# A change to a kernel

A Trainium2 kernel in raw Bass. Each change is traced through the code before it is run; then its result is given, and at the end why.

## The inputs

From the reference program:

~~~python
kernel_name = 'mk_decoder_preln_d2_seqx_r8_ee9d0e'
~~~

The reference program's inputs, by name, type and shape:

~~~text
x: float32 [2, 512, 128]
ctx_1024: float32 [2, 154, 128]
mask_BxSxS2_bk1: bool [2, 512, 154]
L0_attn_w_qkv: float32 [384, 128]
L0_attn_w_proj: float32 [128, 128]
L0_attn_q_norm_w: float32 [8]
L0_attn_k_norm_w: float32 [8]
L0_xattn_Wq: float32 [128, 1024]
L0_xattn_Wk: float32 [128, 1024]
L0_xattn_Wv: float32 [128, 1024]
L0_xattn_Wo: float32 [1024, 128]
L0_xattn_bo: float32 [128]
L0_ffn_ln1_w: float32 [128]
L0_ffn_c_attn_w: float32 [128, 384]
L0_ffn_c_proj_w: float32 [128, 128]
L0_ffn_ln2_w: float32 [128]
L0_ffn_router_w: float32 [128, 8]
L0_ffn_w1: float32 [128, 2048]
L0_ffn_w2: float32 [2048, 128]
L1_xattn_Wq: float32 [128, 128]
L1_xattn_bq: float32 [128]
L1_xattn_Wk: float32 [128, 128]
L1_xattn_bk: float32 [128]
L1_xattn_Wv: float32 [128, 128]
L1_xattn_bv: float32 [128]
L1_ffn_rw1: float32 [128, 128]
L1_ffn_rb1: float32 [128]
L1_ffn_rw2: float32 [128, 8]
L1_ffn_rb2: float32 [8]
L1_ffn_we1: float32 [8, 128, 512]
L1_ffn_be1: float32 [8, 512]
L1_ffn_we2: float32 [8, 512, 128]
L1_ffn_be2: float32 [8, 128]
~~~

## The kernel

This version passes the check below. Parts that the changes do not touch are left out, as marked.

~~~python
from contextlib import ExitStack
import concourse.bass as bass
from concourse import mybir
P = 128
NB = 2
NT = 4
TOK = NT * P
CTX = 154
REM = CTX - P
RP = 32
HC = CTX // 2
H = 16
HD = 8
XD = 64
XC = H * XD // P
NP = H // 2
TERM = 6
SLOT = 64
E = 8
# ... lines 20 to 36 left out
def decoder(nc, a, out):
    with ExitStack() as ctx:
# ... lines 39 to 41 left out
        def sem(name):
            if name not in sems:
                sems[name] = ctx.enter_context(nc.semaphore(name))
            return sems[name]
        bank = [ctx.enter_context(nc.psum_tensor(f"bank{i}", [P, 512], FP)) for i in range(8)]
# ... lines 47 to 90 left out
        qk = sb("qk", [P, 2, NT * H, HD])
        rest = sb("rest", [P, 2, NT * H, HD])
        sq, rope_b = rest, rest
        rms_v = sb("rms_v", [P, 2 * NT * H])
        rms_l = sb("rms_l", [P, 2 * NT * H])
        rms_0 = sb("rms_0", [P, 2 * NT * H])
# ... lines 97 to 100 left out
        qs, ks = (slots[:, i, :].rearrange("p (n c) -> p n c", c=SLOT) for i in range(2))
        v9 = sb("v9", [P, NT, H, 32])
        o_quad = sb("o_quad", [P, TOK])
# ... lines 104 to 108 left out
        rsum = sb("rsum", [P, NT, 4])
        o_tok = sb("o_tok", [P, NT, P])
# ... lines 111 to 144 left out
        def tiles(b):
            return slice(NT * b, NT * b + NT)
        loads = [
# ... lines 148 to 153 left out
            ("qk_w", qk_w[:, 1, :], a["kn"].to_broadcast([P, HD])),
# ... lines 155 to 157 left out
            ("rows", rows[:, 0, :], a["bo"].to_broadcast([P, P])),
            ("rows", rows[:, 1, :], a["ln1"].to_broadcast([P, P])),
            ("rows", rows[:, 2, :], a["ln2"].to_broadcast([P, P])),
            ("rows", rows[:, 3, :], a["bv"].to_broadcast([P, P])),
# ... lines 162 to 172 left out
            ("l1r", rb2[:], a["rb2"].to_broadcast([P, E])),
# ... lines 174 to 178 left out
        for g, _, _ in loads:
            group_size[g] = group_size.get(g, 0) + 16
        def loaded(eng, group):
            eng.wait_ge(sem(f"load_{group}"), group_size[group])
        x_stored = sem("x_stored")
        z_ready = sem("z_ready")
        x_added = sem("x_added")
        zT_full = sem("zT_full")
        zT_ready = sem("zT_ready")
        setup = sem("setup")
        log_in, log_out = sem("log_in"), sem("log_out")
        zeroed = sem("zeroed")
        pre_full, pre_done = sem("pre_full"), sem("pre_done")
        qkv_bank = [bank[i] for i in (1, 2, 3, 0)]
# ... lines 193 to 196 left out
        def _(sp):
            for group, dst, src in loads:
                if group == "moe1":
                    sp.wait_ge(x_added, 4)
                sp.dma_start(dst, src).then_inc(sem(f"load_{group}"), 16)
            out_v = out.rearrange("b (t p) c -> p (b t) c", p=P)
            for b in range(NB):
                sp.wait_ge(x_added, 12 + b + 1)
                sp.dma_start(out_v[:, tiles(b), :], x[:, tiles(b), :]).then_inc(x_stored, 16)
            sp.wait_ge(x_stored, 16 * NB)
        @block.tensor
        def _(pe):
            mm, tr = nc.tensor.matmul, nc.tensor.transpose
            def context(part):
                some = CONTEXT_PARTS[part]
                for i in some:
                    if i >= 4:
                        pe.wait_ge(pre_done, i - 3)
                    o = context_bank(i)
                    kind, b, c = CONTEXT[i]
                    at = b * CTX
                    by_head = wv_x.rearrange("p (c h d) -> p c h d", h=2, d=XD)
                    if kind == "keys":
                        loaded(pe, "ctx")
                        loaded(pe, "wk_x")
                        last = mm(o[:, 0:CTX], wk_x[:, c * P:c * P + P], ctxT[:, at:at + CTX],
                                  start=True, stop=True)
                    elif kind == "values":
                        loaded(pe, "wv_x")
                        last = mm(o[:], ctxT[:, at:at + P], wv_x[:, 512 * c:512 * c + 512],
                                  start=True, stop=True)
                    elif kind == "rest":
                        for h in range(2):
                            last = mm(o[RP * h:RP * h + REM, :], ctxT[:, at + P:at + CTX], by_head[:, :, h, :],
                                      start=True, stop=True)
                    elif kind == "keys1":
                        loaded(pe, "l1kv")
                        last = mm(o[:, 0:CTX], wq_l1[:, 1, :], ctxT[:, at:at + CTX], start=True, stop=True)
                    else:
                        last = mm(o[0:HC, 0:P], ctxT[:, at + c * HC:at + c * HC + HC], wq_l1[:, 2, :],
                                  start=True, stop=True)
                    last.then_inc(pre_full, 1)
            def turn_z(s, b):
                pe.wait_ge(z_ready, 2 * s + b + 1)
                for t in range(NT):
                    last = tr(bank[0][:, t * P:t * P + P], z[:, NT * b + t, :], ident)
                last.then_inc(zT_full, 1)
            def transpose_z(s, b):
                turn_z(s, b)
                pe.wait_ge(zT_ready, zt_index(s, b) + 1)
            def project_qkv(s, b):
                n = 0 if s == 0 else 1
                S = lambda name: sem(f"a{s}_{name}")
                pe.wait_ge(zT_ready, zt_index(s, b) + 1)
                loaded(pe, "att0" if s == 0 else "att2")
                if b == 1:
                    pe.wait_ge(S("max_done"), 8 * NP)
                for t in range(NT):
                    mm(qkv_bank[t][:, 0:3 * P], zT[:, b, t * P:t * P + P], w_qkv[n][:],
                       start=True, stop=True).then_inc(S("qkv_full"), 1)
            def causal_attention(s, b):
                n = 0 if s == 0 else 1
                S = lambda name: sem(f"a{s}_{name}")
                if b == 0:
                    if s == 2:
                        pe.wait_ge(x_added, 2 * s)
# ... lines 263 to 269 stand in the diff
                    pe.wait_ge(pre_done, len(CONTEXT))
                    pe.wait_ge(setup, 1)
                    pe.wait_ge(zeroed, 2)
                def turn_qk(u):
                    g = NP * b + u
                    if u == 0:
                        pe.wait_ge(S("parts_ready"), 3 * (b + 1))
                    elif u < 3:
                        pe.wait_ge(S("qk_turned"), g)
                    else:
                        pe.wait_ge(S("qm_turned"), g - 1)
                    for j, src in enumerate((qs, ks)):
                        for t in range(NT):
                            at, to = t * H + 2 * u, j * TOK + t * P
                            last = tr(bank[0][:].bitcast(BF)[:, to:to + P],
                                      src[:, at:at + 2, :].rearrange("p h c -> p (h c)"), ident_bf[:])
                    last.then_inc(S("qk_full"), 1)
                def turn_qm(u):
                    g = NP * b + u
                    pe.wait_ge(S("max_ready"), g + 1)
                    pe.wait_ge(S("qk_turned"), NP * b + min(max(u + 2, 3), NP))
                    for t in range(NT):
                        at = t * H + 2 * u
                        last = tr(bank[0][:].bitcast(BF)[:, t * P:t * P + P],
                                  qs[:, at:at + 2, :].rearrange("p h c -> p (h c)"), ident_bf[:])
                    last.then_inc(S("qm_full"), 1)
                def raw_scores(u, some):
                    g = NP * b + u
# ... lines 298 to 307 left out
                def scores(u, c):
                    g = NP * b + u
# ... lines 310 to 313 left out
                    for j, at in CHUNKS[c % 3]:
                        k0, w = (1 + c // 3) * TOK + j * P, (NT - j) * P
                        mm(o[:, at:at + w], qkT[:, g % 3, k0:k0 + P], qmT[:, g % 2, j * P:TOK],
                           start=True, stop=False)
                        last = mm(o[:, at:at + P], ident_bf[:], causalT_bf[:], start=False, stop=True)
                    last.then_inc(S("scores_full"), 1)
                def values(u, j):
                    g = NP * b + u
                    if j == 0:
                        if u % 2 == 0 and u:
                            pe.wait_ge(S("o_done"), g // 2)
                        if u == 0 and b:
                            pe.wait_ge(x_added, 2 * s + b)
                        pe.wait_ge(S("pT_ready"), 6 * (g + 1))
                    w = (NT - j) * P
                    for hh in range(2):
                        quarter = 32 * (2 * (u % 2) + hh)
                        last = mm(bank[7][quarter:quarter + 32, j * P:TOK], v9[:, j, 2 * u + hh, :],
                                  pT[:, g % 2, hh, PT_AT[j]:PT_AT[j] + w], start=(j == 0), stop=(j == NT - 1))
                    if j == NT - 1:
                        last.then_inc(S("o_full"), 1)
                def turn_outputs(u):
                    pe.wait_ge(S("quad_ready"), (NP * b + u + 1) // 2)
                    for t in range(NT):
                        last = tr(bank[7][:, t * P:t * P + P], o_quad[:, t * P:t * P + P], ident)
                    last.then_inc(S("quad_full"), 1)
                turn_qk(0)
                raw_scores(0, range(3))
                turn_qk(1)
                raw_scores(0, range(3, 8))
                turn_qk(2)
                raw_scores(1, range(2))
                turn_qm(0)
# ... lines 347 to 352 stand in the diff
                        if u + 1 < NP and c < 4:
                            raw_scores(u + 1, (4 + c,))
                        if u + 2 < NP and c >= 3:
                            raw_scores(u + 2, (c - 3,))
                        if u >= 2 and u % 2 and c == 1:
                            turn_outputs(u - 2)
                        if u:
                            for j in value_steps[c]:
# ... lines 361 to 374 stand in the diff
                pe.wait_ge(S("o_done"), NP // 2 * (b + 1))
                for t in range(NT):
                    last = tr(bank[4][:, t * P:t * P + P], o_tok[:, t, :], ident)
                last.then_inc(S("oT_full"), 1)
                loaded(pe, "proj0" if s == 0 else "att2")
                pe.wait_ge(S("oT_ready"), b + 1)
                for t in range(NT):
                    last = mm(bank[7][:, t * P:t * P + P], oT[:, t * P:t * P + P], w_proj[n][:],
                              start=True, stop=True)
                last.then_inc(S("proj_full"), 1)
            def cross_attention(b):
                S = lambda name: sem(f"x_{name}")
                transpose_z(1, b)
                loaded(pe, "wq_x")
                pe.wait_ge(x_added, 2 + b)
# ... lines 390 to 406 left out
                def transposes(i):
# ... lines 408 to 415 left out
                    for hh in range(2):
                        at = (2 * (g % 2) + hh) * P
                        last = tr(o[:, at:at + P], xp[:, g % 4, hh, 0:P], ident)
# ... lines 419 to 422 left out
                def values(c, part):
# ... lines 424 to 431 left out
                    else:
                        pe.wait_ge(S("rT_ready"), g + 1)
                        mm(bank[7][:], vr[:, b, c, :], xrT[:, g % 2, :], start=False, stop=True,
                           skip_group_check=True).then_inc(S("o_full"), 1)
# ... lines 436 to 452 left out
            def experts(s):
                n, fc = (0, F0) if s == 3 else (1, F1)
                S = lambda name: sem(f"m{s}_{name}")
# ... lines 456 to 459 left out
                def logits(b):
# ... lines 461 to 464 left out
                    src, w = (zT[:, b, :], router) if s == 3 else (rT, rw2)
                    for t in range(NT):
                        last = mm(bank[1][:, t * E:t * E + E], src[:, t * P:t * P + P], w[:],
# ... lines 468 to 494 left out
                def second_bias(b):
# ... lines 496 to 498 left out
                    else:
                        pe.wait_ge(x_added, 2 * s + b)
# ... lines 501 to 504 left out
                pe.wait_ge(x_added, 2 * s)
# ... lines 506 to 526 left out
            def divergence_attention():
                S = lambda name: sem(f"d_{name}")
                pe.wait_ge(x_added, 8)
# ... lines 530 to 555 left out
                for b in range(NB):
# ... lines 557 to 561 left out
                    last.then_inc(S("o_full"), 1)
            def cross_attention_1():
                S = lambda name: sem(f"c_{name}")
                for b in range(NB):
                    transpose_z(5, b)
                    pe.wait_ge(x_added, 8 + b + 1)
# ... lines 568 to 582 left out
                for b in range(NB):
# ... lines 584 to 590 left out
                    last.then_inc(S("o_full"), 1)
            context(0)
            pe.wait_ge(pre_done, CONTEXT_PARTS[1][0])
            loaded(pe, "con")
            for b in range(NB):
                causal_attention(0, b)
            for b in range(NB):
                cross_attention(b)
            for b in range(NB):
                causal_attention(2, b)
# ... lines 601 to 605 left out
        def _(act):
            af = nc.scalar.activation
            own = sem("act_own")
            own_n = [0]
            def link(ins):
                own_n[0] += 1
                ins.then_inc(own, 1)
                act.wait_ge(own, own_n[0])
# ... lines 614 to 616 left out
            def layer_norm():
                norms[0] += 1
                act.wait_ge(log_in, norms[0])
                link(af(ln_log[:], ln_var[:], ACT.Ln))
                af(ln_r0[:], ln_log[:], ACT.Exp, scale=-0.5).then_inc(log_out, 1)
            def copy_zT(s, b):
                act.wait_ge(zT_full, zt_index(s, b) + 1)
                nc.scalar.copy(zT[:, b, :], bank[0][:]).then_inc(zT_ready, 1)
            def context(part):
                for i in CONTEXT_PARTS[part]:
                    act.wait_ge(pre_full, i + 1)
                    o = context_bank(i)
                    kind, b, c = CONTEXT[i]
                    if kind == "keys":
                        last = nc.scalar.copy(kTx[:, b, c, :], o[:, 0:CTX])
                    elif kind == "values":
                        last = nc.scalar.copy(vx[:, b, 8 * c:8 * c + 8, :], o[:].rearrange("p (h d) -> p h d", d=XD))
                    elif kind == "rest":
                        for h in range(2):
                            rows_h = slice(RP * h, RP * h + REM)
                            last = nc.scalar.copy(vr[rows_h, b, :, XD * h:XD * h + XD],
                                                  o[rows_h, :].rearrange("p (c d) -> p c d", d=XD))
                    elif kind == "keys1":
                        loaded(act, "cols")
                        last = af(k1T[:, b, :], o[:, 0:CTX], ACT.Identity, bias=bk)
# ... lines 642 to 682 stand in the diff
                    if part == 0:
                        act.wait_ge(S("qk_full"), g + 1)
                        nc.scalar.copy(qkT[:, g % 3, 0:TOK], o[:, 0:TOK])
                        return
                    r = slice(SLOT * (part - 1), SLOT * part)
                    last = nc.scalar.copy(qkT[r, g % 3, part * TOK:part * TOK + TOK], o[r, TOK:2 * TOK])
                    if part == 2:
                        last.then_inc(S("qk_turned"), 1)
                def copy_qmT(u):
                    g = NP * b + u
                    act.wait_ge(S("qm_full"), g + 1)
                    nc.scalar.copy(qmT[:, g % 2, :], bank[0][:].bitcast(BF)[:, 0:TOK]).then_inc(S("qm_turned"), 1)
                for u in range(3):
                    for part in range(3):
                        copy_qkT(u, part)
                copy_qmT(0)
                for u in range(NP):
# ... lines 700 to 705 stand in the diff
                        at, w = TOK * (c % 3), TOK if c % 3 < 2 else TOK // 2
                        af(pT[:, g % 2, c // 3, at:at + w], bank[4 + m % 3][:, 0:w], ACT.Exp)\
                            .then_inc(S("pT_ready"), 1)
                        if u and u + 2 < NP and c < 3:
                            copy_qkT(u + 2, c)
                        if b == 1 and u == NORM_UNIT and c == 0:
# ... lines 712 to 721 stand in the diff
                S = lambda name: sem(f"x_{name}")
                copy_zT(1, b)
                for c in range(XC):
                    act.wait_ge(S("q_full"), XC * b + c + 1)
                    nc.scalar.copy(qTx[:, c, :], bank[c % 2][:]).then_inc(S("q_ready"), 1)
                n = XC * NT
                def exps(i):
                    g = n * b + i
                    act.wait_ge(S("max_done"), g + 1)
                    if g >= 4:
                        act.wait_ge(S("rT_full"), g - 3)
                    for hh in range(2):
                        last = af(xp[:, g % 4, hh, 0:CTX], xs[:, g % 2, hh, :], ACT.Exp,
                                  bias=xneg[:, g % 2, hh:hh + 1], scale=-1.0,
                                  accum_out=xsum[:, g % 4, hh:hh + 1])
                    last.then_inc(S("p_ready"), 1)
                def copy_pT(k):
                    g = n // 2 * b + k
                    act.wait_ge(S("pT_full"), g + 1)
                    if g >= 4:
                        act.wait_ge(S("o_full"), g // 2 - 1)
                    at = g % 2 * 2 * P
                    nc.scalar.copy(xpT[:, g // 2 % 2, :, at:at + 2 * P].rearrange("p h (t q) -> p t h q", t=2),
# ... lines 745 to 751 left out
            def experts(s):
                fc = F0 if s == 3 else F1
                S = lambda name: sem(f"m{s}_{name}")
                def router_input(b):
                    if s == 6:
                        act.wait_ge(S("r_full"), b + 1)
                        af(rT[:], bank[0][:], ACT.Silu, bias=rb1).then_inc(S("r_ready"), 1)
                def exp_logits(b):
                    act.wait_ge(S("gate_in"), b + 1)
                    af(g_e[:], logit[:], ACT.Exp).then_inc(S("gate_out"), 1)
                copy_zT(s, 0)
                router_input(0)
                exp_logits(0)
                for g in range(NB * E):
                    for c in range(fc):
# ... lines 767 to 771 left out
                        if s == 3:
                            ins = af(hT[:, m % 8, :], bank[2 + m % 4][:], ACT.Gelu)
                        else:
                            ins = af(hT[:, m % 8, :], bank[2 + m % 4][:], ACT.Silu, bias=be1[:, f:f + 1])
                        ins.then_inc(S("h_ready"), 1)
                    if g == 0:
                        copy_zT(s, 1)
# ... lines 779 to 782 left out
                    if s == 6 and g % E == BIAS_STEP:
                        act.wait_ge(S("gT_full"), g // E + 1)
                        nc.scalar.copy(gateT[:], bank[0][0:E, :]).then_inc(S("gT_ready"), 1)
# ... lines 786 to 791 left out
            def divergence_attention():
                S = lambda name: sem(f"d_{name}")
                for b in range(NB):
                    act.wait_ge(S("max_ready"), b + 1)
                    for t in range(NT):
                        ins = af(a_scr[b][:, t, :], z[:, NT * b + t, :], ACT.Exp, bias=a_max[:, b, t:t + 1],
                                 accum_out=a_sum[:, b, t:t + 1])
                    link(ins)
                    af(a_log[:, b, :], a_sum[:, b, :], ACT.Ln).then_inc(S("log_ready"), 1)
                for b in range(NB):
                    act.wait_ge(S("nb_ready"), b + 1)
                    for t in range(NT):
                        af(a_p[b][:, t, :], z[:, NT * b + t, :], ACT.Exp, bias=a_nb[:, b, t:t + 1])\
                            .then_inc(S("p_ready"), 1)
                for b in range(NB):
                    act.wait_ge(S("t_full"), 2 * b + 1)
                    nc.scalar.copy(a_pT[b], bank[6 if b else 0][:]).then_inc(S("t_ready"), 1)
                    act.wait_ge(S("t_full"), 2 * b + 2)
                    nc.scalar.copy(a_lpT[b], bank[7 if b else 1][:]).then_inc(S("t_ready"), 1)
                for b in range(NB):
                    act.wait_ge(S("ent_ready"), b + 1)
                    for t in range(NT):
                        act.wait_ge(S("s_full"), NT * b + t + 1)
                        af(b_p[b][:, t, :], bank[2 + t][:], ACT.Exp, bias=a_nent[:, b, t:t + 1],
                           accum_out=b_sum[:, b, t:t + 1]).then_inc(S("e_ready"), 1)
                for b in range(NB):
                    for t in range(NT):
                        act.wait_ge(S("eT_full"), NT * b + t + 1)
                        nc.scalar.copy(b_pT[b][:, t, :], bank[6 * b + t % 2][:]).then_inc(S("eT_ready"), 1)
            def cross_attention_1():
                S = lambda name: sem(f"c_{name}")
                def queries(b):
                    copy_zT(5, b)
                    act.wait_ge(S("q_full"), b + 1)
                    af(q1T[b], bank[6 if b else 1][:], ACT.Identity, bias=bq).then_inc(S("q_ready"), 1)
                queries(0)
                layer_norm()
                for b in range(NB):
# ... lines 830 to 832 left out
                    for t in range(NT):
                        af(b_p[b][:, t, 0:CTX], bank[2 + 2 * b + t // 2][:, t % 2 * CTX:t % 2 * CTX + CTX], ACT.Exp,
                           bias=c_neg[:, b, t:t + 1], scale=L1X_SCALE, accum_out=b_sum[:, b, t:t + 1])\
                            .then_inc(S("p_ready"), 1)
                for b in range(NB):
                    for i in range(2):
                        act.wait_ge(S("pT_full"), 2 * b + i + 1)
                        nc.scalar.copy(b_pT[b][0:HC, i, :], bank[2 + 2 * b + i][0:HC, :]).then_inc(S("pT_ready"), 1)
            use_log_exp()
            layer_norm()
            context(0)
            layer_norm()
            for b in range(NB):
                causal_attention(0, b)
# ... lines 847 to 851 left out
            for b in range(NB):
                causal_attention(2, b)
# ... lines 854 to 862 left out
        def _(pool):
            nc.gpsimd.memset(v9[:, :, :, HD + 1:32], 0.0)
            nc.gpsimd.memset(v9[:, :, :, HD:HD + 1], 1.0)
            nc.gpsimd.memset(vr, 0.0)
            nc.gpsimd.memset(qs[:, :, TERM * HD:SLOT], 0.0)
            nc.gpsimd.memset(ks[:, :, TERM * HD + 2:SLOT], 0.0)
            nc.gpsimd.memset(ks[:, :, TERM * HD:TERM * HD + 2], 1.0).then_inc(zeroed, 1)
            pool.wait_ge(zeroed, 1)
# ... lines 871 to 873 left out
            last.then_inc(zeroed, 1)
            for g in range(NB * XC * NT):
                pool.wait_ge(sem("x_rs_ready"), g + 1)
                nc.gpsimd.tensor_tensor(xq[:, g % 4, :, 0:REM], xp[:, g % 4, :, P:CTX],
                                        xrs[:, g % 4, :].unsqueeze(2).to_broadcast([P, 2, REM]), ALU.mult)
                p = xp[:, g % 4, :, 0:P]
                nc.gpsimd.tensor_tensor(p, p, xrs[:, g % 4, :].unsqueeze(2).to_broadcast([P, 2, P]), ALU.mult)\
                    .then_inc(sem("x_p_normed"), 1)
        @block.vector
        def _(dve):
            v = nc.vector
            own = sem("dve_own")
            own_n = [0]
            def link(ins):
                own_n[0] += 1
                ins.then_inc(own, 1)
                dve.wait_ge(own, own_n[0])
            norms = [0]
            def inverse_root(r, r0, var, tmp):
                link(v.tensor_tensor(tmp, r0, r0, ALU.mult))
                link(v.tensor_tensor(tmp, tmp, var, ALU.mult))
                link(v.tensor_scalar(tmp, tmp, -0.5, 1.5, ALU.mult, ALU.add))
                link(v.tensor_tensor(r, r0, tmp, ALU.mult))
            def layer_norm(b, src, dst, weight=None, done=None):
                norms[0] += 1
                for t in range(NT):
                    ins = v.bn_stats(ln_stats[:, t, :], src[:, NT * b + t, :])
                link(ins)
                for t in range(NT):
                    ins = v.bn_aggr(ln_mv[:, t, :], ln_stats[:, t, :])
                link(ins)
                v.tensor_scalar(ln_var[:], ln_mv[:, :, 1], EPS_LN, None, ALU.add).then_inc(log_in, 1)
# ... lines 906 to 908 left out
                for t in range(NT):
                    ins = v.tensor_scalar(dst[:, NT * b + t, :], src[:, NT * b + t, :], ln_mv[:, t, 0:1],
                                          ln_r[:, t:t + 1], ALU.subtract, ALU.mult)
                if weight is not None:
                    link(ins)
                    d = dst[:, tiles(b), :]
                    ins = v.tensor_tensor(d, d, weight.unsqueeze(1).to_broadcast([P, NT, P]), ALU.mult)
                if done is None:
                    link(ins)
                else:
                    ins.then_inc(done, 1)
# ... lines 920 to 928 left out
            def make_constants():
# ... lines 930 to 932 left out
                loaded(dve, "qk_w")
                link(v.tensor_scalar(qk_w[:, 0, :], qk_w[:, 0, :], SELF_SCALE, None, ALU.mult))
                half = HD // 2
                for i in range(2):
                    v.tensor_tensor(rope_c[:, i], cos, qk_w[:, i, :].unsqueeze(1).to_broadcast([P, NT, HD]),
                                    ALU.mult)
                    for h in range(2):
                        link(v.tensor_tensor(
# ... lines 941 to 947 stand in the diff
                    rows_t = slice(t * H, t * H + H)
# ... lines 949 to 974 stand in the diff
                    v.tensor_scalar(rms_v[:], rms_v[:], 1.0 / HD, EPS_RMS, ALU.mult, ALU.add)\
                        .then_inc(S("rms_in"), 1)
                    dve.wait_ge(S("rms_in"), b + 1)
# ... lines 978 to 983 stand in the diff
                            sh = slice(half * h, half * h + half)
                            so = slice(half - half * h, HD - half * h)
                            link(v.tensor_tensor(
                                rope_b[:, i, :, sh].rearrange("p (t h) d -> p t h d", t=NT),
                                qk[:, i, :, so].rearrange("p (t h) d -> p t h d", t=NT),
                                rope_s[:, i, :, sh].unsqueeze(2).to_broadcast([P, NT, H, half]), ALU.mult))
                        q_i = qk[:, i].rearrange("p (t h) d -> p t h d", t=NT)
# ... lines 991 to 1010 stand in the diff
                    dve.wait_ge(S("raw_full"), n_item + 1)
                    if n_item >= 2:
                        dve.wait_ge(S("max_done"), n_item - 1)
                    hh, t = i % 2, i // 2
                    w = (t + 1) * P
                    v.tensor_tensor_reduce(s_scr[:, i % 2, 0:w], bank[1 + n_item % 3][:, 0:w], causal[:, TOK - w:TOK],
                                           1.0, LOWEST, ALU.add, ALU.max, top[:, g % 2, t, hh:hh + 1])\
                        .then_inc(S("max_done"), 1)
                    if i < 7:
                        return
                    dve.wait_ge(S("max_done"), 8 * (g + 1))
                    q_t = qs.rearrange("p (t h) c -> p t h c", t=NT)[:, :, 2 * u:2 * u + 2, :]
                    link(v.tensor_scalar(q_t[:, :, :, TERM * HD], top[:, g % 2], -1.0, None, ALU.mult))
# ... lines 1024 to 1039 stand in the diff
                for u in range(NP):
# ... lines 1041 to 1058 stand in the diff
                S = lambda name: sem(f"x_{name}")
                n = XC * NT
                if b == 0:
                    loaded(dve, "mask")
                    loaded(dve, "rows")
                    dve.wait_ge(pre_done, len(CONTEXT))
                    for vb in range(NB):
                        for h in range(2):
                            ins = v.tensor_tensor(v1[:, vb, h, :], v1[:, vb, h, :], bv_row[0:HC, :], ALU.add)
                    v.memset(xq, 0.0)
                    link(v.tensor_scalar(mask[:], mask8[:], LOWEST, None, ALU.mult))
                def maxima(i):
# ... lines 1071 to 1075 left out
                    for hh in range(2):
                        ins = v.tensor_tensor_reduce(xs[:, g % 2, hh, :], bank[2 * (g % 2) + hh][:, 0:CTX],
                                                     mask[:, NT * b + t, :], -X_SCALE, -LOWEST, ALU.add,
                                                     ALU.min, xneg[:, g % 2, hh:hh + 1])
                    ins.then_inc(S("max_done"), 1)
                def invert(i):
                    g = n * b + i
                    dve.wait_ge(S("p_ready"), g + 1)
                    v.reciprocal(xrs[:, g % 4, :], xsum[:, g % 4, :]).then_inc(S("rs_ready"), 1)
                def copy_rT(c):
                    g = XC * b + c
                    dve.wait_ge(S("rT_full"), NT * (g + 1))
                    if g >= 2:
                        dve.wait_ge(S("o_full"), g - 1)
                    v.tensor_copy(xrT[:, g % 2, :], bank[6][0:2 * RP, :]).then_inc(S("rT_ready"), 1)
                def copy_oT(c):
                    g = XC * b + c
                    dve.wait_ge(S("o_full"), g + 1)
# ... lines 1094 to 1105 left out
                xb = x[:, tiles(b), :]
                loaded(dve, "rows")
                link(v.tensor_tensor(xb, xb, bo.unsqueeze(1).to_broadcast([P, NT, P]), ALU.add))
                dve.wait_ge(S("proj_full"), b + 1)
                v.tensor_tensor(xb, xb, bank[7][:].rearrange("p (t c) -> p t c", t=NT), ALU.add)\
                    .then_inc(x_added, 1)
                dve.wait_ge(x_added, 2 + b + 1)
            def gate_logits(s, b):
                S = lambda name: sem(f"m{s}_{name}")
                dve.wait_ge(S("logit_full"), b + 1)
                src = bank[1][:, 0:NT * E].rearrange("p (t e) -> p t e", t=NT)
                if s == 3:
                    link(v.tensor_copy(logit[:], src))
                else:
                    loaded(dve, "l1r")
                    link(v.tensor_tensor(logit[:], src, rb2[:].unsqueeze(1).to_broadcast([P, NT, E]), ALU.add))
                link(v.tensor_reduce(g_max[:], logit[:], AX, ALU.max))
                v.tensor_tensor(logit[:], logit[:], g_max[:].unsqueeze(2).to_broadcast([P, NT, E]), ALU.subtract)\
                    .then_inc(S("gate_in"), 1)
            def gates(s, b):
                S = lambda name: sem(f"m{s}_{name}")
                dve.wait_ge(S("gate_in"), b + 1)
                dve.wait_ge(S("gate_out"), b + 1)
                if s == 3:
                    link(v.tensor_reduce(g_sum[:], g_e[:], AX, ALU.add))
                    link(v.reciprocal(g_sum[:], g_sum[:]))
                    link(v.tensor_tensor(g_e[:], g_e[:], g_sum[:].unsqueeze(2).to_broadcast([P, NT, E]), ALU.mult))
                by = g_e if s == 3 else logit
                for t in range(NT):
                    mine = by[:, t, :].unsqueeze(2).to_broadcast([P, E, E])
                    others = by[:, t, :].unsqueeze(1).to_broadcast([P, E, E])
# ... lines 1137 to 1139 left out
                    ins = v.tensor_tensor(ge, ge, tri, ALU.mult)
                link(ins)
                link(v.tensor_tensor(g_cmp[:], g_cmp[:], g_eq[:], ALU.add))
                link(v.tensor_reduce(g_rank[:], g_cmp[:], AX, ALU.add))
                ge = g_e[:].rearrange("p t e -> p (t e)")
                link(v.scalar_tensor_tensor(ge, g_rank[:], 1.5, ge, ALU.is_lt, ALU.mult))
                link(v.tensor_reduce(g_sum[:], g_e[:], AX, ALU.add))
                link(v.reciprocal(g_sum[:], g_sum[:]))
                v.tensor_tensor(gate[:, b], g_e[:], g_sum[:].unsqueeze(2).to_broadcast([P, NT, E]), ALU.mult)\
                    .then_inc(S("gate_ready"), 1)
                dve.wait_ge(S("gate_ready"), b + 1)
            def experts(s):
                S = lambda name: sem(f"m{s}_{name}")
# ... lines 1153 to 1156 left out
                for g in range(NB * E):
                    b, e = divmod(g, E)
                    dve.wait_ge(S("e_full"), g + 1)
                    for t in range(NT):
                        dst = total[:, NT * b + t, :]
                        ins = v.scalar_tensor_tensor(dst, bank[6 + g % 2][:, t * P:t * P + P], gate[:, b, t, e:e + 1],
                                                     dst, ALU.mult, ALU.add)
                    ins.then_inc(S("e_done"), 1)
# ... lines 1165 to 1173 left out
                    v.tensor_tensor(xb, xb, tb, ALU.add).then_inc(x_added, 1)
                    dve.wait_ge(x_added, 2 * s + b + 1)
                    if s == 3:
                        next_input(4, b)
            def divergence_attention():
                S = lambda name: sem(f"d_{name}")
# ... lines 1180 to 1192 left out
                for b in range(NB):
                    dve.wait_ge(S("lp_ready"), NT * (b + 1))
                    dve.wait_ge(S("p_ready"), NT * (b + 1))
                    for t in range(NT):
                        ins = v.tensor_tensor_reduce(a_scr[b][:, t, :], a_p[b][:, t, :], a_lp[b][:, t, :], 1.0, 0.0,
# ... lines 1198 to 1206 left out
            def add_normed(s, b, full, o):
                dve.wait_ge(full, b + 1)
                for t in range(NT):
                    xt = x[:, NT * b + t, :]
                    ins = v.scalar_tensor_tensor(xt, o[:, t * P:t * P + P], b_rs[:, b, t:t + 1], xt,
                                                 ALU.mult, ALU.add)
                ins.then_inc(x_added, 1)
                dve.wait_ge(x_added, 2 * s + b + 1)
                next_input(s + 1, b)
            def cross_attention_1():
                S = lambda name: sem(f"c_{name}")
                for b in range(NB):
                    dve.wait_ge(S("s_full"), b + 1)
                    for i in range(2):
                        ins = v.tensor_reduce(c_max[:, b, 2 * i:2 * i + 2], bank[2 + 2 * b + i][:, 0:2 * CTX]
# ... lines 1222 to 1234 left out
            dve.wait_ge(zeroed, 2)
# ... lines 1236 to 1256 left out
def kernel(**inputs):
# ... lines 1258 to 1277 left out
    ins = {
# ... lines 1279 to 1302 left out
~~~

## The check

Each version is built for the chip and then run in the instruction-level simulator with its race detector on. The run must end, and the outputs must be finite and agree with the reference within bounds. A version can fail by a data race, a semaphore race, a deadlock, NaN or inf, wrong values, a read of memory that it has not written, or a refusal by the build. The simulator fills memory that was never written with NaN and refuses most reads of bytes that still belong to an earlier tile.

## Change 1, to the kernel above

~~~diff
--- before.py
+++ after.py
@@ -263,7 +263,7 @@
                     turn_z(s, 0)
                     project_qkv(s, 0)
                 pe.wait_ge(S("v_ready"), b + 1)
-                pe.wait_ge(S("qk_copied"), 2 * (b + 1))
+                pe.wait_ge(S("v_copied"), b + 1)
                 if s == 0 and b == 0:
                     context(1)
                     context(2)
@@ -347,6 +347,8 @@
                 raw_scores(1, range(2, 4))
                 for u in range(NP):
                     pe.wait_ge(S("qm_turned"), NP * b + u + 1)
+                    if u == NP - 1 and b == 0:
+                        turn_z(s, 1)
                     value_steps = VALUES_AFTER_EVEN if u % 2 else VALUES_AFTER_ODD
                     for c in range(6):
                         scores(u, c)
@@ -361,14 +363,12 @@
                                 values(u - 1, j)
                         if c == 4 and u + 1 < NP:
                             turn_qm(u + 1)
-                        if c == 1 and u == NP - 1 and b == 0:
-                            turn_z(s, 1)
+                        if u == NP - 1 and b == 0 and c == 2:
+                            project_qkv(s, 1)
                     if u + 2 < NP:
                         raw_scores(u + 2, (3,))
                     if u + 3 < NP:
                         turn_qk(u + 3)
-                if b == 0:
-                    project_qkv(s, 1)
                 for j in range(NT):
                     values(NP - 1, j)
                 turn_outputs(NP - 1)
@@ -642,41 +642,52 @@
                     else:
                         last = nc.scalar.copy(v1[:, b, c, :], o[0:HC, 0:P])
                     last.then_inc(pre_done, 1)
-            def copy_qkv(s, b):
+            def copy_qk(s, b):
                 S = lambda name: sem(f"a{s}_{name}")
-                act.wait_ge(zeroed, 2)
                 for t in range(2):
                     act.wait_ge(S("qkv_full"), NT * b + t + 1)
                     rows_t = slice(t * H, t * H + H)
                     src = qkv_bank[t][:, 0:3 * P].rearrange("p (j h d) -> p j h d", j=3, h=H)
                     af(qk[:, 0, rows_t, :], src[:, 0], ACT.Copy, scale=1.0 if s == 0 else SELF_SCALE)
-                    nc.scalar.copy(qk[:, 1, rows_t, :], src[:, 1])
-                    if b and t == 0:
-                        act.wait_ge(S("o_full"), NP)
-                    nc.scalar.copy(v9[:, t, :, 0:HD], src[:, 2]).then_inc(S("qk_copied"), 1)
+                    nc.scalar.copy(qk[:, 1, rows_t, :], src[:, 1]).then_inc(S("qk_copied"), 1)
+            def copy_v(s, b):
+                S = lambda name: sem(f"a{s}_{name}")
+                if b:
+                    act.wait_ge(S("o_full"), NP)
+                else:
+                    act.wait_ge(zeroed, 2)
+                for t in range(2):
+                    ins = nc.scalar.copy(v9[:, t, :, 0:HD],
+                                         qkv_bank[t][:, 2 * P:3 * P].rearrange("p (h d) -> p h d", h=H))
+                ins.then_inc(S("v_copied"), 1)
+            def inverse_rms(s, b):
+                S = lambda name: sem(f"a{s}_{name}")
+                act.wait_ge(S("rms_in"), b + 1)
+                link(af(rms_l[:], rms_v[:], ACT.Ln))
+                af(rms_0[:], rms_l[:], ACT.Exp, scale=-0.5).then_inc(S("rms_out"), 1)
+            def write_part(i, dst, at, times):
+                n = NT * H
+                src = (qk[:, i] if at == 0 else rest[:, i]).unsqueeze(2).to_broadcast([P, n, times, HD])
+                return nc.scalar.copy(dst[:, :, at:at + times * HD].rearrange("p n (r d) -> p n r d", r=times), src)
+            def first_parts(s, b):
+                act.wait_ge(sem(f"a{s}_qk_ready"), b + 1)
+                write_part(0, qs, 0, 3)
+                write_part(1, ks, 0, 1).then_inc(sem(f"a{s}_part1"), 1)
             def causal_attention(s, b):
                 S = lambda name: sem(f"a{s}_{name}")
                 if b == 0:
                     copy_zT(s, 0)
-                    copy_qkv(s, 0)
-                if s == 0 and b == 0:
-                    context(1)
-                if s == 0:
-                    act.wait_ge(S("rms_in"), b + 1)
-                    link(af(rms_l[:], rms_v[:], ACT.Ln))
-                    af(rms_0[:], rms_l[:], ACT.Exp, scale=-0.5).then_inc(S("rms_out"), 1)
-                if s == 0 and b == 0:
-                    context(2)
-                act.wait_ge(S("qk_ready"), b + 1)
-                n = NT * H
-                def parts(i, dst, at, times):
-                    src = (qk[:, i] if at == 0 else rest[:, i]).unsqueeze(2).to_broadcast([P, n, times, HD])
-                    return nc.scalar.copy(dst[:, :, at:at + times * HD].rearrange("p n (r d) -> p n r d", r=times), src)
-                parts(0, qs, 0, 3)
-                parts(1, ks, 0, 1).then_inc(S("part1"), 1)
+                    copy_qk(s, 0)
+                    copy_v(s, 0)
+                    if s == 0:
+                        context(1)
+                        inverse_rms(s, 0)
+                        context(2)
+                if b == 0 or s == 0:
+                    first_parts(s, b)
                 act.wait_ge(S("rest1"), b + 1)
-                parts(0, qs, 3 * HD, 2)
-                parts(1, ks, HD, 1).then_inc(S("part2"), 1)
+                write_part(0, qs, 3 * HD, 2)
+                write_part(1, ks, HD, 1).then_inc(S("part2"), 1)
                 def copy_qkT(u, part):
                     g = NP * b + u
                     o = bank[0][:].bitcast(BF)
@@ -700,6 +711,8 @@
                     g = NP * b + u
                     if g >= 2:
                         act.wait_ge(S("o_full"), g - 1)
+                    if b == 0 and u == NP - 1:
+                        copy_zT(s, 1)
                     for c in range(6):
                         m = 6 * g + c
                         act.wait_ge(S("scores_full"), m + 1)
@@ -712,10 +725,14 @@
                             layer_norm()
                         if u + 1 < NP and c == 4:
                             copy_qmT(u + 1)
-                        if b == 0 and u == NP - 1 and c == 2:
-                            copy_zT(s, 1)
+                        if b == 0 and u == NP - 1 and c == 4:
+                            copy_qk(s, 1)
                 if b == 0:
-                    copy_qkv(s, 1)
+                    if s == 0:
+                        inverse_rms(s, 1)
+                    else:
+                        first_parts(s, 1)
+                    copy_v(s, 1)
                 act.wait_ge(S("oT_full"), b + 1)
                 nc.scalar.copy(oT[:, :], bank[4][:]).then_inc(S("oT_ready"), 1)
             def cross_attention(b):
@@ -941,7 +958,33 @@
                             rope_s[:, i, :, half * h:half * h + half], sin[:, :, half * h:half * h + half],
                             qk_w[:, i, half - half * h:HD - half * h].unsqueeze(1).to_broadcast([P, NT, half]),
                             ALU.mult))
-            def copy_qkv(s, b):
+            def copy_v(s, b):
+                S = lambda name: sem(f"a{s}_{name}")
+                if b:
+                    dve.wait_ge(S("o_full"), NP)
+                for t in range(2, NT):
+                    ins = v.tensor_copy(v9[:, t, :, 0:HD],
+                                        qkv_bank[t][:, 2 * P:3 * P].rearrange("p (h d) -> p h d", h=H))
+                ins.then_inc(S("v_ready"), 1)
+            def add_projected(s, b):
+                dve.wait_ge(sem(f"a{s}_proj_full"), b + 1)
+                dst = x if s == 0 else y
+                v.tensor_tensor(dst[:, tiles(b), :], dst[:, tiles(b), :],
+                                bank[7][:].rearrange("p (t c) -> p t c", t=NT), ALU.add).then_inc(x_added, 1)
+                dve.wait_ge(x_added, 2 * s + b + 1)
+            def copy_quad(s, b, k):
+                S = lambda name: sem(f"a{s}_{name}")
+                dve.wait_ge(S("o_full"), NP * b + 2 * k + 2)
+                v.tensor_copy(o_quad[:], bank[7][:]).then_inc(S("quad_ready"), 1)
+            def outputs(s, b, k):
+                S = lambda name: sem(f"a{s}_{name}")
+                dve.wait_ge(S("quad_full"), NP // 2 * b + k + 1)
+                o = bank[7][:].rearrange("p (t h d) -> p t h d", t=NT, h=4)
+                link(v.reciprocal(rsum[:], o[:, :, :, HD]))
+                dst = o_tok[:].rearrange("p t (h d) -> p t h d", h=H)[:, :, 4 * k:4 * k + 4, :]
+                v.tensor_tensor(dst, o[:, :, :, 0:HD], rsum[:].unsqueeze(3).to_broadcast([P, NT, 4, HD]),
+                                ALU.mult).then_inc(S("o_done"), 1)
+            def prepare(s, b):
                 S = lambda name: sem(f"a{s}_{name}")
                 for t in range(2, NT):
                     dve.wait_ge(S("qkv_full"), NT * b + t + 1)
@@ -949,26 +992,16 @@
                     src = qkv_bank[t][:, 0:3 * P].rearrange("p (j h d) -> p j h d", j=3, h=H)
                     v.tensor_scalar(qk[:, 0, rows_t, :], src[:, 0], 1.0 if s == 0 else SELF_SCALE, None,
                                     ALU.mult)
-                    v.tensor_copy(qk[:, 1, rows_t, :], src[:, 1])
-                    if b and t == 2:
-                        dve.wait_ge(S("o_full"), NP)
-                    ins = v.tensor_copy(v9[:, t, :, 0:HD], src[:, 2])
-                ins.then_inc(S("v_ready"), 1)
-            def add_projected(s, b):
-                dve.wait_ge(sem(f"a{s}_proj_full"), b + 1)
-                dst = x if s == 0 else y
-                v.tensor_tensor(dst[:, tiles(b), :], dst[:, tiles(b), :],
-                                bank[7][:].rearrange("p (t c) -> p t c", t=NT), ALU.add).then_inc(x_added, 1)
-                dve.wait_ge(x_added, 2 * s + b + 1)
-            def causal_attention(s, b):
-                S = lambda name: sem(f"a{s}_{name}")
+                    ins = v.tensor_copy(qk[:, 1, rows_t, :], src[:, 1])
+                link(ins)
                 if b == 0:
-                    copy_qkv(s, 0)
-                dve.wait_ge(S("v_ready"), b + 1)
+                    copy_v(s, 0)
                 dve.wait_ge(S("qk_copied"), 2 * (b + 1))
                 n = NT * H
                 both = qk[:].rearrange("p i n d -> p (i n) d")
                 link(v.memset(qs[:, :, TERM * HD:TERM * HD + 2], 0.0))
+                if s == 2:
+                    dve.sem_inc(S("qk_ready"), 1)
                 if s == 0:
                     link(v.tensor_tensor(sq[:].rearrange("p i n d -> p (i n) d"), both, both, ALU.mult))
                     link(v.tensor_reduce(rms_v[:], sq[:].rearrange("p i n d -> p (i n) d"), AX, ALU.add))
@@ -978,6 +1011,11 @@
                     dve.wait_ge(S("rms_out"), b + 1)
                     inverse_root(rms_l[:], rms_0[:], rms_v[:], rms_t[:])
                     link(v.tensor_tensor(both, both, rms_l[:].unsqueeze(2).to_broadcast([P, 2 * n, HD]), ALU.mult))
+                if b == 1:
+                    copy_quad(s, 0, NP // 2 - 1)
+                    outputs(s, 0, NP // 2 - 1)
+                    copy_v(s, 1)
+                if s == 0:
                     half = HD // 2
                     for i in range(2):
                         for h in range(2):
@@ -991,20 +1029,24 @@
                         link(v.tensor_tensor(q_i, q_i, rope_c[:, i].unsqueeze(2).to_broadcast([P, NT, H, HD]),
                                              ALU.mult))
                     link(v.tensor_tensor(both, both, rope_b[:].rearrange("p i n d -> p (i n) d"), ALU.add))
-                dve.sem_inc(S("qk_ready"), 1)
-                if b == 1:
-                    add_projected(s, 0)
+                    dve.sem_inc(S("qk_ready"), 1)
                 dve.wait_ge(S("part1"), b + 1)
                 v.tensor_tensor(rest[:, 0], qk[:, 0], qs[:, :, 0:HD], ALU.subtract)
                 v.tensor_tensor(rest[:, 1], qk[:, 1], ks[:, :, 0:HD], ALU.subtract)\
                     .then_inc(S("rest1"), 1)
                 dve.wait_ge(S("rest1"), b + 1)
+                if b == 1:
+                    add_projected(s, 0)
                 dve.wait_ge(S("part2"), b + 1)
                 v.tensor_tensor(qs[:, :, 5 * HD:6 * HD], rest[:, 0], qs[:, :, 3 * HD:4 * HD], ALU.subtract)\
                     .then_inc(S("parts_ready"), 1)
                 v.tensor_tensor(ks[:, :, 2 * HD:3 * HD], rest[:, 1], ks[:, :, HD:2 * HD], ALU.subtract)
                 v.tensor_copy(ks[:, :, 3 * HD:5 * HD], ks[:, :, 0:2 * HD]).then_inc(S("parts_ready"), 1)
                 v.tensor_copy(ks[:, :, 5 * HD:6 * HD], ks[:, :, 0:HD]).then_inc(S("parts_ready"), 1)
+            def causal_attention(s, b):
+                S = lambda name: sem(f"a{s}_{name}")
+                if b == 0:
+                    prepare(s, 0)
                 def maximum(n_item):
                     g, i = divmod(n_item, 8)
                     u = g % NP
@@ -1024,16 +1066,6 @@
                     v.scalar_tensor_tensor(q_t[:, :, :, TERM * HD + 1], top[:, g % 2], -1.0,
                                            q_t[:, :, :, TERM * HD], ALU.mult, ALU.subtract)\
                         .then_inc(S("max_ready"), 1)
-                def copy_quad(k):
-                    dve.wait_ge(S("o_full"), NP * b + 2 * k + 2)
-                    v.tensor_copy(o_quad[:], bank[7][:]).then_inc(S("quad_ready"), 1)
-                def outputs(k):
-                    dve.wait_ge(S("quad_full"), NP // 2 * b + k + 1)
-                    o = bank[7][:].rearrange("p (t h d) -> p t h d", t=NT, h=4)
-                    link(v.reciprocal(rsum[:], o[:, :, :, HD]))
-                    dst = o_tok[:].rearrange("p t (h d) -> p t h d", h=H)[:, :, 4 * k:4 * k + 4, :]
-                    v.tensor_tensor(dst, o[:, :, :, 0:HD], rsum[:].unsqueeze(3).to_broadcast([P, NT, 4, HD]),
-                                    ALU.mult).then_inc(S("o_done"), 1)
                 first, end = 8 * NP * b, 8 * NP * (b + 1)
                 for n_item in range(first, first + 12):
                     maximum(n_item)
@@ -1041,18 +1073,18 @@
                     if b == 1 and u == NORM_UNIT:
                         next_input(s + 1, 0)
                     if u >= 2 and u % 2:
-                        copy_quad(u // 2 - 1)
+                        copy_quad(s, b, u // 2 - 1)
                     for n_item in range(first + 12 + 8 * u, min(first + 20 + 8 * u, end)):
                         maximum(n_item)
                         if u >= 2 and u % 2 and n_item == first + 13 + 8 * u:
-                            outputs(u // 2 - 1)
+                            outputs(s, b, u // 2 - 1)
                     if u == NP - 1:
-                        outputs(u // 2 - 1)
-                copy_quad(NP // 2 - 1)
-                outputs(NP // 2 - 1)
+                        outputs(s, b, u // 2 - 1)
                 if b == 0:
-                    copy_qkv(s, 1)
+                    prepare(s, 1)
                 else:
+                    copy_quad(s, 1, NP // 2 - 1)
+                    outputs(s, 1, NP // 2 - 1)
                     add_projected(s, 1)
                     next_input(s + 1, 1)
             def cross_attention(b):
~~~

### Trace

1. Hunks in order.
- PE entry: the wait on `qk_copied` becomes one on `v_copied`, guarding banks 1 and 2.
- PE u loop: `turn_z(s, 1)` (bank 0) moves to the head of u = 7. `project_qkv(s, 1)` (banks 1, 2, 3, 0) moves from after the loop to c == 2 of u = 7.
- ACT: `copy_qkv` splits into `copy_qk` (qk) and `copy_v` (v9, new semaphore `v_copied`). `inverse_rms`, `write_part` and `first_parts` are hoisted. The `zeroed` wait moves into `copy_v` for b = 0.
- ACT u loop: `copy_zT(s, 1)` moves to the head of u = 7, and `copy_qk(s, 1)` follows the exp of c == 4. After the loop come `inverse_rms` (s = 0) or `first_parts` (s = 2), then `copy_v(s, 1)`.
- DVE: `copy_v`, `copy_quad`, `outputs` and `prepare` are hoisted. For s = 2, `qk_ready` is raised early. The last quad of b = 0 and `add_projected(s, 0)` now run inside `prepare(s, 1)`.

2. Is bank 0 free when `turn_z(s, 1)` writes it at u = 7? PE has just waited for `qm_turned` >= 8, so ACT has finished reading qm unit 7. `turn_qm(7)`, issued at u = 6, c = 4, waited for `qk_turned` >= min(max(9,3),8) = 8, so all qkT copies are done too. Scores use banks 4 to 6, raw scores 1 to 3, values 7. Bank 0 is free.

3. `project_qkv(s, 1)` runs after `scores(7,2)`. It waits for `zT_ready`, so bank 0 has been read before tile 3 overwrites it. It also waits for `max_done` >= 64, so banks 1 to 3 are drained. Can both arrive? ACT gives `zT_ready` before any exp of u = 7, after `o_full` >= 6, which values(5) raised during PE's u = 6. DVE's maxima end at u = 6 (items 60 to 63), and their last raw scores (7, 4..7) were issued at u = 6, c = 0..3. Both waits are met without anything later on PE.

4. ACT at u = 7: the exp of c = 4 comes first, then `copy_qk` waits for `qkv_full` >= 5 and 6. PE issued those projections before `scores(7,3)`, so the exp of c = 5 still follows. Does the qk write collide with a reader of b = 0? DVE read qk for `rest` before `rest1`, which ACT waited for; ACT's own reads ended with `part1`, which DVE waited for before `rest`. No reader is left.

5. DVE at u = 7: `copy_quad(s, 0, 2)` wants `o_full` 6; the maxima range from 68 to 64 is empty; `outputs(s, 0, 2)` wants `quad_full` 3, from `turn_outputs(5)` at c = 1, whose `quad_ready` target is (5+1)//2 = 3. That gives `o_done` 3, needed by values(6,0). Only then does `prepare(s, 1)` start, so PE is not starved. The exact entries of `value_steps` are left out.

6. `prepare(s, 1)` waits for `qkv_full` 7 and 8 and writes qk tiles 2 and 3, linked. It then waits for `qk_copied` 4 and memsets qs columns 48 and 49. Could PE still be reading those? All qk and qm transposes were retired before PE issued the projection, per step 2. DVE is safe there.

7. Case s = 0, b = 1. DVE raises `rms_in` 2 and waits for `rms_out` 2. ACT's `inverse_rms(s, 1)` stands after the exp of m = 47, which needs `scores(7,5)`, which needs nothing new from DVE. Next DVE's `copy_quad(s, 0, 3)` wants `o_full` 8 from values(7), which needs `pT_ready` 48, already given. `turn_outputs(7)` wants `quad_ready` 4, then `outputs` gives `o_done` 4. PE turns o_tok into bank 4, whose exp m = 45 lies below `pT_ready` 48. ACT's `copy_v(s, 1)` needs only `o_full` 8, then it copies oT. The projection follows. No cycle.

8. Then DVE's `copy_v(s, 1)`, rope, `qk_ready` 2, and a wait for `part1` 2. ACT enters `causal_attention(0, 1)` after oT, where `first_parts` runs. `rest1` is raised before `add_projected(s, 0)`, so ACT's second parts proceed in parallel. `proj_full` 1 depends on oT alone, already available. `x_added` still rises to 1 for b = 0, the value values(0,0) of b = 1 waits for (2*s + b = 1).

9. Case s = 2, b = 1. `qk_ready` comes after the linked memset, by `dve.sem_inc`. Are all qk bytes settled? DVE's tiles were linked, ACT's were covered by `qk_copied` 4. `first_parts(2, 1)` after the loop writes qs 0:24 and ks 0:8, disjoint from the memset. It precedes `copy_v`, and PE needs only `pT_ready` 48 for values(7). In `causal_attention(2, 1)` the test `b == 0 or s == 0` skips it, so `part1` counts exactly once per b.

10. v9: does writing overlap values reads of b = 0? Both `copy_v` versions wait for `o_full` >= 8 when b is 1. For s = 2, b = 0, `qkv_full` comes from PE after its earlier values; ACT waited on it in `copy_qk`, DVE in `prepare`.

11. The dropped `zeroed` wait: ACT now waits in `copy_v(b = 0)`, before v9, before context(2) writes vr, and before `first_parts`. DVE's v9 and qs writes no longer get it through `qk_copied`. `dve.wait_ge(zeroed, 2)` stands in the main DVE sequence; the lines around it are left out, but the only printed lines before it are definitions, so it likely precedes the calls that write v9 and qs.

12. PSUM release. For b = 1, PE enters after `v_ready` 2 and `v_copied` 2. Those are the last reads of banks 3, 0 and of 1, 2. ScalarE is strict FIFO by the Trainium skill's PSUM page, and the `v_copied` copy follows the qk copies. During the copies ACT reads banks 1 and 2 and DVE reads 3 and 0, so no two engines share a bank, as that page demands. PE meanwhile writes 4 to 7. context(1) also follows both waits at b = 0; `context_bank` is left out.

13. rest, used as sq and rope_b: DVE rewrites it in `prepare(s, 1)`. ACT's reads in b = 0 ended with `part2`, waited for by DVE. rms_l: ACT rewrites it after `rms_in` 2, beyond DVE's linked reads. o_tok for b = 1 is written after `proj_full` 1, hence after PE's transposes. o_quad's third use ended with `quad_full` 3.

14. Names and operands: `half` stays inside `prepare`, `write_part` defines its own `n`, `maximum` uses neither. The v copies take PSUM sources into SBUF on ACT and DVE, legal engines. `v_copied` adds two semaphores; the total is not printed in full.

15. Weighing: no fault appears. The riskiest access is the early projection into banks 0 to 3 while b = 0 is unfinished. It is closed by `pe.wait_ge(S("max_done"), 8 * NP)` with `zT_ready`, and the release by `pe.wait_ge(S("v_ready"), b + 1)` and `pe.wait_ge(S("v_copied"), b + 1)`. The forecast is a pass, the leftover doubt lying in unprinted lines.

Verdict before the run: it passes the check (chance of passing: 87 in 100).

### Result

The version passed the check.

## Why change 1 passed

A near version deadlocked:

~~~text
DeadlockException: Deadlock detected!
simulate(): machine quiescent with 41 timeline(s) still parked — deadlock:
  core 0 I-134: parked on SemWait { wait: SyncWait { sync_type: semaphore, id: 131, ant_name: Some("a0_v_ready"), wait_mode: sem_ge_imm, wait_value: Some(1), wait_reg: None }, receive_overhead_ns: 12 }
  core 0 I-4226: parked on SemWait { wait: SyncWait { sync_type: semaphore, id: 109, ant_name: Some("pre_full"), wait_mode: sem_ge_imm, wait_value: Some(9), wait_reg: None }, receive_overhead_ns: 8 }
[cut]
~~~

From that version to this one:

~~~diff
--- before.py
+++ after.py
@@ -995,4 +995,6 @@
                     ins = v.tensor_copy(qk[:, 1, rows_t, :], src[:, 1])
                 link(ins)
+                if b == 0:
+                    copy_v(s, 0)
                 dve.wait_ge(S("qk_copied"), 2 * (b + 1))
                 n = NT * H
@@ -1013,5 +1015,5 @@
                     copy_quad(s, 0, NP // 2 - 1)
                     outputs(s, 0, NP // 2 - 1)
-                copy_v(s, b)
+                    copy_v(s, 1)
                 if s == 0:
                     half = HD // 2
~~~

The easiest place to break is the entry of the first block, `s == 0`, `b == 0`, where three queues depend on each other in a fixed order. PE waits with `pe.wait_ge(S("v_ready"), b + 1)` before it runs `context(1)`. ACT runs `context(1)`, which waits on `pre_full`, before `inverse_rms(s, 0)`, which raises `rms_out`. DVE waits on `rms_out` inside `prepare`. So `v_ready` must be raised ahead of that wait. The lines `if b == 0:` and `copy_v(s, 0)`, placed before `dve.wait_ge(S("qk_copied"), 2 * (b + 1))`, do this.

The near version called `copy_v(s, b)` only after the `rms_out` block. DVE then needs ACT, ACT needs PE's context matmuls, and PE needs DVE's `v_ready`. The message shows two sides of the ring: `a0_v_ready` parked at 1 and `pre_full` parked at 9. The third, DVE on `rms_out`, is likely; the printed part does not name it.

For `b == 1` the late `copy_v(s, 1)` is safe. ACT's `inverse_rms(s, 1)` precedes its own `copy_v(s, 1)` and needs no later PE work beyond scores already issued.

The rule comes from the code: each queue meets its waits in program order, so an increment must not stand behind a wait that depends on it.

The trace in hindsight. The forecast was right, but the deciding ring was not traced. Step 7 follows `rms_in`, `rms_out` and `copy_v` only for b = 1. Step 12 notes that context(1) "follows both waits at b = 0" and stops short of asking whether DVE can raise `v_ready` before ACT's `inverse_rms(s, 0)`. On recount, one clause of step 11 is false: it says that DVE's v9 writes "no longer" get the `zeroed` wait through `qk_copied`, but in the old code DVE's `copy_qkv(s, 0)` already wrote v9 before DVE waited for `qk_copied`, so only the qs writes lost that path. The conclusion of the step, which rests on `dve.wait_ge(zeroed, 2)`, is not affected. Steps 5, 11, 12 and 14 touch left-out lines (`value_steps`, the main DVE sequence, `context_bank`, the semaphore total). The pass settles the doubts on `value_steps`, the `zeroed` order and the semaphore total for the check; a run on the chip is not run.

To carry over. When a split copy routine is moved past a wait on another engine, trace the first block separately from the later ones: see whether the engine that answers the wait has earlier work that itself needs the moved increment.
